# Two alternating accumulators for the attention-times-values product, with a later output copy and a simpler order of matmuls

A Trainium2 kernel in raw Bass, reviewed for correctness before it was run.

## The reference

~~~python
import numpy as np
import jax
import jax.numpy as jnp
def _softmax(x, axis=-1):
    return jax.nn.softmax(x, axis=axis)
def _gelu(x):
    return jax.nn.gelu(x, approximate=True)
def _silu(x):
    return jax.nn.silu(x)
def _sigmoid(x):
    return jax.nn.sigmoid(x)
def _layernorm(x, axis=-1, eps=1e-05):
    m = jnp.mean(x, axis=axis, keepdims=True)
    v = jnp.var(x, axis=axis, keepdims=True)
    return (x - m) / jnp.sqrt(v + eps)
def _scatter_add(tgt, idx, src, axis=0):
    return tgt.at[idx].add(src)
def _segment_sum(src, seg, n):
    return jax.ops.segment_sum(src, seg, n)
kernel_name = 'mk_adaln_d1_jaxref_r4_0b277d'
def setup_inputs(seed: int=0):
    np.random.seed(seed)
    _w = jnp.asarray
    def _L0_attn_setup():
        import jax, jax.numpy as jnp
        import numpy as np
        DIM = 256
        NUM_HEADS = 16
        HEAD_DIM = DIM // NUM_HEADS
        key = jax.random.key(seed)
        ks = jax.random.split(key, 10)
        B, T, D = (2, 512, DIM)
        s = 1.0 / np.sqrt(D)
        inp = {'x': jax.random.normal(ks[0], (B, T, D), dtype=jnp.float32), 'W_q': jax.random.normal(ks[1], (D, D), dtype=jnp.float32) * s, 'b_q': jnp.zeros((D,), dtype=jnp.float32), 'W_k': jax.random.normal(ks[2], (D, D), dtype=jnp.float32) * s, 'b_k': jnp.zeros((D,), dtype=jnp.float32), 'W_v': jax.random.normal(ks[3], (D, D), dtype=jnp.float32) * s, 'b_v': jnp.zeros((D,), dtype=jnp.float32), 'W_o': jax.random.normal(ks[4], (D, D), dtype=jnp.float32) * s, 'b_o': jnp.zeros((D,), dtype=jnp.float32), 'W_s': jax.random.normal(ks[5], (D, D), dtype=jnp.float32) * s}
        return inp
    _L0_attn_in = _L0_attn_setup()
    def _L0_ffn_setup():
        import jax, jax.numpy as jnp
        import numpy as np
        B, S, HID, DFF, E, K = (4, 512, 256, 1024, 8, 512)
        key = jax.random.key(seed)
        ks = jax.random.split(key, 4)
        sc_h = 1.0 / np.sqrt(HID)
        sc_f = 1.0 / np.sqrt(DFF)
        return {'x': jax.random.normal(ks[0], (B, S, HID), jnp.float32), 'router_w': jax.random.normal(ks[1], (HID, E), jnp.float32) * sc_h, 'router_b': jnp.zeros((E,), jnp.float32), 'w1': jax.random.normal(ks[2], (E, HID, DFF), jnp.float32) * sc_h, 'b1': jnp.zeros((E, DFF), jnp.float32), 'w2': jax.random.normal(ks[3], (E, DFF, HID), jnp.float32) * sc_f, 'b2': jnp.zeros((E, HID), jnp.float32)}
    _L0_ffn_in = _L0_ffn_setup()
    _L0_c = _w((lambda *s: np.random.randn(*s).astype(np.float32) * 0.05)(2, 256))
    _L0_wmod = _w((lambda *s: np.random.randn(*s).astype(np.float32) * 0.05)(256, 6 * 256) * 256 ** (-0.5))
    _d = {'L0_attn_x': _L0_attn_in['x'], 'L0_attn_W_q': _L0_attn_in['W_q'], 'L0_attn_b_q': _L0_attn_in['b_q'], 'L0_attn_W_k': _L0_attn_in['W_k'], 'L0_attn_b_k': _L0_attn_in['b_k'], 'L0_attn_W_v': _L0_attn_in['W_v'], 'L0_attn_b_v': _L0_attn_in['b_v'], 'L0_attn_W_o': _L0_attn_in['W_o'], 'L0_attn_b_o': _L0_attn_in['b_o'], 'L0_attn_W_s': _L0_attn_in['W_s'], 'L0_ffn_router_w': _L0_ffn_in['router_w'], 'L0_ffn_router_b': _L0_ffn_in['router_b'], 'L0_ffn_w1': _L0_ffn_in['w1'], 'L0_ffn_b1': _L0_ffn_in['b1'], 'L0_ffn_w2': _L0_ffn_in['w2'], 'L0_ffn_b2': _L0_ffn_in['b2'], 'L0_c': _L0_c, 'L0_wmod': _L0_wmod}
    _x0 = _d['L0_attn_x']
    _d['L0_attn_x'] = jax.random.normal(jax.random.fold_in(jax.random.key(seed), 1), (2, 2048, 256), dtype=_x0.dtype)
    del _x0
    return _d
def reference(L0_attn_x, L0_attn_W_q, L0_attn_b_q, L0_attn_W_k, L0_attn_b_k, L0_attn_W_v, L0_attn_b_v, L0_attn_W_o, L0_attn_b_o, L0_attn_W_s, L0_ffn_router_w, L0_ffn_router_b, L0_ffn_w1, L0_ffn_b1, L0_ffn_w2, L0_ffn_b2, L0_c, L0_wmod):
    def _L0_attn_ref(x, W_q, b_q, W_k, b_k, W_v, b_v, W_o, b_o, W_s):
        import jax, jax.numpy as jnp
        import numpy as np
        DIM = 256
        NUM_HEADS = 16
        HEAD_DIM = DIM // NUM_HEADS
        B, T, D = x.shape
        H, Hd = (NUM_HEADS, HEAD_DIM)
        q = x @ W_q + b_q
        k = x @ W_k + b_k
        v = x @ W_v + b_v
        q = q @ W_s
        q = q.reshape(B, T, H, Hd).transpose(0, 2, 1, 3)
        k = k.reshape(B, T, H, Hd).transpose(0, 2, 1, 3)
        v = v.reshape(B, T, H, Hd).transpose(0, 2, 1, 3)
        scores = jnp.einsum('bhqd,bhkd->bhqk', q, k) / jnp.sqrt(jnp.float32(Hd))
        attn = jax.nn.softmax(scores, axis=-1)
        out = jnp.einsum('bhqk,bhkd->bhqd', attn, v)
        out = out.transpose(0, 2, 1, 3).reshape(B, T, D)
        return out @ W_o + b_o
    def _L0_ffn_ref(x, router_w, router_b, w1, b1, w2, b2):
        import jax, jax.numpy as jnp
        import numpy as np
        B, S, HID, DFF, E, K = (4, 512, 256, 1024, 8, 512)
        b, s, h = x.shape
        xf = x.reshape(-1, h)
        logits = xf @ router_w + router_b
        scores = jax.nn.softmax(logits, axis=-1)
        G, idx = jax.lax.top_k(scores.T, K)
        toks = xf[idx]
        h1 = jax.nn.relu(jnp.einsum('ekh,ehf->ekf', toks, w1) + b1[:, None, :])
        eo = jnp.einsum('ekf,efh->ekh', h1, w2) + b2[:, None, :]
        contrib = (eo * G[..., None]).reshape(-1, h)
        y = jnp.zeros_like(xf).at[idx.reshape(-1)].add(contrib)
        return y.reshape(b, s, h)
    x = L0_attn_x
    mod = (_silu(L0_c) @ L0_wmod).reshape(L0_c.shape[0], 6, 1, -1)
    sa, ca, ga, sb, cb, gb = (mod[:, 0], mod[:, 1], mod[:, 2], mod[:, 3], mod[:, 4], mod[:, 5])
    ga = (2 * (ga >= 0) - 1) * jnp.maximum(jnp.abs(ga), 0.25)
    gb = (2 * (gb >= 0) - 1) * jnp.maximum(jnp.abs(gb), 0.25)
    h = _layernorm(x, axis=-1) * (1 + ca) + sa
    x = x + ga * _L0_attn_ref(h, L0_attn_W_q, L0_attn_b_q, L0_attn_W_k, L0_attn_b_k, L0_attn_W_v, L0_attn_b_v, L0_attn_W_o, L0_attn_b_o, L0_attn_W_s)
    h = _layernorm(x, axis=-1) * (1 + cb) + sb
    x = x + gb * _L0_ffn_ref(h, L0_ffn_router_w, L0_ffn_router_b, L0_ffn_w1, L0_ffn_b1, L0_ffn_w2, L0_ffn_b2)
    return x
_drawn_inputs = setup_inputs
def setup_inputs(seed=0):
    import zlib
    import numpy as np
    out = dict(_drawn_inputs(seed))
    spreads = {'L0_attn_b_q': (0.0, 0.8),
     'L0_attn_b_k': (0.0, 2.0),
     'L0_attn_b_v': (0.0, 0.275),
     'L0_attn_b_o': (0.0, 0.307),
     'L0_ffn_router_b': (0.0, 0.8),
     'L0_ffn_b1': (0.0, 0.8),
     'L0_ffn_b2': (0.0, 0.8)}
    factors = {'L0_attn_W_q': 3.173, 'L0_attn_W_k': 3.078, 'L0_attn_W_v': 2.971, 'L0_attn_W_s': 3.15}
    for name, (base, spread) in spreads.items():
        noise = np.random.default_rng([zlib.crc32(name.encode()), seed]).standard_normal(out[name].shape)
        drawn = base * np.exp(spread * noise) if base else spread * noise
        out[name] = jnp.asarray(drawn.astype(out[name].dtype))
    for name, factor in factors.items():
        out[name] = (out[name] * factor).astype(out[name].dtype)
    return out
~~~

## The kernel before

This version passed the check below.

Parts that the change does not touch are left out, as marked.

~~~python
from contextlib import ExitStack
import concourse.bass as bass
from concourse import mybir
F32 = mybir.dt.float32
BF16 = mybir.dt.bfloat16
F32R = mybir.dt.float32r
I32 = mybir.dt.int32
U32 = mybir.dt.uint32
ALU = mybir.AluOpType
ACT = mybir.ActivationFunctionType
AX = mybir.AxisListType
P = 128
NB = 2
T = 2048
D = 256
KD = D // P
H = 16
HD = D // H
G = NB * H
KT = T // P
NT = NB * KT
CH = 512
CT = CH // P
NCH = T // CH
EPS = 1e-5
SCALE = float(HD) ** -0.5
E = 8
FF = 1024
NF = FF // P
CAP = 512
CC = CAP // P
SPLIT = 3
SCORE_BANKS = 3
PIECES = 2
PAIRS_Q = (0, 0, 1)
PAIRS_K = (0, 1, 0)
KROWS = HD * len(PAIRS_Q)
MROWS = KROWS + PIECES
HALF = 64
NBUF = 3
PAD = 192
HALVES = 2
TH = T // HALVES
UNITS = G * HALVES
STEPS = UNITS * KT
STRIP = TH // 4
QT = TH // P
LEAD = 8
AHEAD = KT + LEAD
EARLY = 3
EARLY_GROUPS = 25
LAG = 3
PTS = 6
HG = D // HD // KD
BITS = 7
PLAIN = 2
TAKEN = 2 * CAP
TOPBIT = 29
# ... lines 59 to 73 left out
def adaln_moe_block(nc, x, w_q, b_q, w_k, b_k, w_v, b_v, w_o, b_o, w_s, router_w, router_b,
                    w1, b1, w2, b2, c, w_mod, out):
    ctx = ExitStack()
    with ctx:
        ctx.enter_context(nc.allow_non_contiguous_dma("small columns of biases"))
        def sb(name, shape, dt=F32):
            return ctx.enter_context(nc.sbuf_tensor(name, shape, dt))
        def sem(name):
            return ctx.enter_context(nc.semaphore(name))
        q_parts = nc.dram_tensor("q_parts", (PIECES, D, NB * T + PAD), F32, kind="Internal").ap()
        k_parts = nc.dram_tensor("k_parts", (PIECES, D, NB * T + PAD), F32, kind="Internal").ap()
        m_dram = nc.dram_tensor("m_rows", (UNITS, PIECES, 2, CH), F32, kind="Internal").ap()
        r_dram = nc.dram_tensor("inverse_sums", (G // HG * HALVES, HG, TH), F32, kind="Internal").ap()
        o_dram = nc.dram_tensor("o_rows", (UNITS, P, STRIP), F32, kind="Internal").ap()
        h2_dram = nc.dram_tensor("h2_rows", (NB * T, D), F32, kind="Internal").ap()
        ps = ctx.enter_context(nc.psum_tensor("ps", [P, 8 * 512], F32))
# ... lines 90 to 110 left out
        qp = sb("qp", [P, NBUF, T // 2], F32R)
        kp = sb("kp", [P, NBUF, T], F32R)
        pt = sb("pt", [P, PTS, TH])
        v_st = sb("v_st", [P, NBUF, KT, 32])
        pmax = sb("pmax", [P, 2, 2 * KT])
        rowmax = sb("rowmax", [P, 32])
        rowmax_t = sb("rowmax_t", [P, 32])
        m_parts = sb("m_parts", [P, 2, PIECES, 32])
        o_sb = sb("o_sb", [P, 2, STRIP])
        sums_c = sb("sums_c", [P, HALVES, TH // HD])
        stage_a = sb("stage_a", [P, 2, CT * D])
# ... lines 122 to 143 left out
        high_made, parts_made = sem("high_made"), sem("parts_made")
        operands_in = [sem(f"operands_in{u}") for u in range(NBUF)]
        maxima_in = [sem(f"maxima_in{i}") for i in range(2)]
        maxima_saved = [sem(f"maxima_saved{i}") for i in range(2)]
# ... lines 148 to 156 left out
        def place_maxima(sp, u):
# ... lines 158 to 163 left out
            for half in range(2):
                at = HALF * half + KROWS
                sp.dma_start(qp[at:at + PIECES, h % NBUF, f * CH:(f + 1) * CH].bitcast(F32),
                             m_dram[u, :, half]).then_inc(maxima_in[u % 2], 16)
        def split_maxima(pool, g, u):
# ... lines 169 to 175 left out
        def fill_group(pe, n, slot):
            u, k = divmod(n, KT)
            h, f = divmod(u, HALVES)
            r, a, c = h % NBUF, f * (QT // 2) + k // NCH, k % NCH
            for half in range(2):
                rows = slice(HALF * half, HALF * half + KROWS)
# ... lines 182 to 184 left out
        def reduce_group(dve, v, n, slot):
            u, k = divmod(n, KT)
            dve.wait_ge(groups_full, n + 1)
            v.reduce_max(pmax[:, u % 2, 2 * k:2 * k + 2], slot.rearrange("p (f t) -> p f t", f=2),
                         AX.X).then_inc(groups_out, 1)
            if k == KT - 1:
                dve.wait_ge(groups_out, n + 1)
                if u > 0:
# ... lines 193 to 201 left out
        xb = with_x.enter_context(nc.sbuf_tensor("xb", [P, NT, D], F32))
        side = xb[:].rearrange("p t d -> p (t d)")
        side_used = 0
        def on_side(rows, *shape):
# ... lines 206 to 211 left out
            spread = " ".join(names)
            return side[0:rows, at:at + n].rearrange(f"p ({spread}) -> p {spread}", **dict(zip(names, shape)))
        wq_sb, ws_sb, wk_sb, wv_sb, wqt, wqs = (on_side(P, KD, D) for _ in range(6))
        wmod_sb = v_all[:].rearrange("p t d -> p (t d)")[:, (NT - 12) * D:].rearrange("p (k n) -> p k n", k=KD)
# ... lines 216 to 237 left out
        PIECE_TILES = ((0, CT), (CT, 2 * CT), (2 * CT, KT), (KT, NT))
        GROUPS_OF = {NCH: ("u3", "t", "v0", "v1")}
# ... lines 240 to 242 left out
        def group_at(n, place):
            if place not in GROUPS_OF.get(n, ()):
                return None
            return sum(len(GROUPS_OF[m]) for m in range(NCH, n)) + GROUPS_OF[n].index(place)
        first_slot = bank(5, 2)
        def unit_bank(n, u):
            return bank(2 + u if n < NCH else 2 + u % 2)
        def v_bank(n, half):
            return bank(6 + half if n < NCH else 4 + 3 * half)
        def unit_bias(u):
            return (bqs_col, bk_col)[u // 2][:, u % 2:u % 2 + 1]
        def stored_by(u, n):
            of_head = (len(PAIRS_Q), 0, 2 * len(PAIRS_K), 0)[u]
            return 16 * (n + of_head * min(n, NCH))
        def project_sp(sp):
            def load_x(j):
# ... lines 259 to 288 left out
            sp.wait_ge(minus_set, 1)
            for u in range(NBUF):
                for half in range(2):
                    at = HALF * half + KROWS
                    sp.dma_start(kp[at:at + PIECES, u, :].bitcast(F32).rearrange("r (c t) -> r c t", t=CH),
                                 minus.unsqueeze(1).broadcast_to([PIECES, NCH, CH])).then_inc(minus_in, 16)
            for n in range(chunks):
                if n == chunks - 1:
                    place_maxima(sp, 0)
                for u in range(4):
                    store_unit(n, u)
                    if n < NCH and u == 0:
                        place_first_queries(n)
                    if n < NCH and u == 2:
                        place_first_keys(n)
                    if n in (NCH, NCH + 1) and u > 0:
                        head = n - NCH + 1
                        if n == NCH and u == 1:
                            for w in range(4):
                                sp.wait_ge(stored[w], stored_by(w, NCH))
                        load_rows(sp, head, slice(head * HD, (head + 1) * HD), slice(0, T), u - 1)
        def project_pool(pool):
            nc.gpsimd.iota(iota_i[:], pattern=[[1, P]], base=P, channel_multiplier=-1).then_inc(iota_done, 1)
            nc.gpsimd.memset(v_st[:, :, :, HD:32], 0.0).then_inc(link_pool_sem, 1)
            pool.wait_ge(link_pool_sem, 1)
            nc.gpsimd.memset(v_st[:, :, :, HD:HD + 1], 1.0).then_inc(link_pool_sem, 1)
            pool.wait_ge(link_pool_sem, 2)
            nc.gpsimd.memset(rowmax[:], 0.0).then_inc(link_pool_sem, 1)
# ... lines 317 to 327 left out
        def project_act(act):
# ... lines 329 to 361 left out
            for n in range(chunks):
# ... lines 363 to 368 left out
                if n < NB:
                    act.wait_ge(gates_full, n + 1)
                    nc.scalar.copy(mod_row[:, n].rearrange("p m d -> p (m d)"), bank(6, 2)).then_inc(gates_out, 1)
                if n + 1 < chunks:
                    modulate(n + 1)
# ... lines 374 to 380 left out
        def project_dve(dve):
# ... lines 382 to 415 left out
            def reduce_at(n, place):
                m = group_at(n, place)
                if m is not None:
                    reduce_group(dve, v, m, first_slot)
            dve.wait_ge(iota_done, 1)
# ... lines 421 to 450 left out
            for n in range(chunks):
# ... lines 452 to 462 left out
                if n == 0:
                    dve.wait_ge(xc_in[2], 16)
                    measure(2 * CT, KT)
                    spread(2)
                    invert_root(2)
                if n == 1:
                    dve.wait_ge(xc_in[3], 16)
                    measure(KT, KT + KT // 2)
                if n == 2:
                    measure(KT + KT // 2, NT)
                    spread(3)
                    invert_root(3)
# ... lines 475 to 481 left out
        def scores(pe, s, half):
            u, kt = divmod(s, KT)
            h, f = divmod(u, HALVES)
            n = s * 2 + half
            if kt == 0 and half == 0:
                pe.wait_ge(maxima_in[u % 2], (u // 2 + 1) * 32)
            if n == 0:
                pe.wait_ge(minus_in, 16 * 2 * NBUF)
            if n == 2:
                pe.wait_ge(low_done, chunks * 4 - 1)
            if n >= SCORE_BANKS:
                pe.wait_ge(scores_out, n - SCORE_BANKS + 1)
            rows = slice(HALF * half, HALF * half + MROWS)
            nc.tensor.matmul(bank(n % SCORE_BANKS), kp[rows, h % NBUF, kt * P:(kt + 1) * P],
                             qp[rows, h % NBUF, f * CH:(f + 1) * CH], start=True, stop=True).then_inc(scores_full, 1)
        def project_pe(pe):
            mm = nc.tensor.matmul
            def turn_chunk(n):
                if n < NCH:
# ... lines 501 to 510 left out
            def unit(n, u):
# ... lines 512 to 515 left out
                for k in range(KD):
                    last = mm(unit_bank(n, u), w[:, k, (u % 2) * P:(u % 2 + 1) * P], h_t[n % 2][:, k, :],
                              start=k == 0, stop=k == KD - 1)
                last.then_inc(unit_full, 1)
            def values(n, half):
# ... lines 521 to 527 left out
                for t in range(2):
                    for k in range(KD):
                        tok = (half * 2 + t) * P
                        last = mm(v_bank(n, half)[:, t * D:(t + 1) * D], h_t[n % 2][:, k, tok:tok + P],
                                  wv_sb[:, k, :], start=k == 0, stop=k == KD - 1)
                last.then_inc(v_full, 1)
            def gates(b):
# ... lines 535 to 537 left out
                for half in range(2):
                    for k in range(KD):
                        last = mm(bank(6 + half), silu_b[:, k, b, :],
                                  wmod_sb[:, k, 2 * D + half * 512:2 * D + (half + 1) * 512],
                                  start=k == 0, stop=k == KD - 1)
                last.then_inc(gates_full, 1)
            def columns(m, which, dst):
                for mt in range(KD):
                    for k in range(KD):
                        at = which * D + mt * P
                        last = mm(dst[:, (m * KD + mt) * NB:(m * KD + mt + 1) * NB], wmod_sb[:, k, at:at + P],
                                  c_t[:, 1, k, :], start=k == 0, stop=k == KD - 1)
                return last
            def group_after(n, place):
                m = group_at(n, place)
                if m is None:
                    return
                if m == 0:
                    pe.wait_ge(stored[0], stored_by(0, NCH))
# ... lines 557 to 569 left out
            for mt in range(KD):
                for m in range(KD):
                    mm(bank(2)[:, mt:mt + 1], ws_sb[:, m, mt * P:(mt + 1) * P], bq_col[:, m:m + 1],
                       start=m == 0, stop=m == KD - 1)
            pe.wait_ge(shift_in, 16)
            pe.wait_ge(silu_done, 1)
            columns(0, 0, bank(3))
            columns(1, 1, bank(3)).then_inc(cols_full, 1)
            pe.wait_ge(wqt_out, 1)
            for i in range(KD):
                for m in range(KD):
                    last = mm(bank(5)[:, i * D:(i + 1) * D], wqt[:, m, i * P:(i + 1) * P], ws_sb[:, m, :],
                              start=m == 0, stop=m == KD - 1)
            last.then_inc(wqs_full, 1)
            turn_chunk(0)
            pe.wait_ge(setup_out, 1)
            pe.wait_ge(w_in, 16 * 4)
            for n in range(chunks):
                pe.wait_ge(ht_ready, n * 2 + 2)
                for u in range(4):
                    unit(n, u)
                    group_after(n, f"u{u}")
                if n < NB:
                    gates(n)
                if n == 2:
                    pe.wait_ge(late_in, 16 * 6)
                    pe.wait_ge(v_out, n * 2)
                    columns(0, 3, bank(6)[:, P:])
                    columns(1, 4, bank(6)[:, P:])
                    nc.tensor.transpose(bank(6)[:, 0:E * NF], b1_rows[:],
                                        ident[0:E * NF, 0:E * NF]).then_inc(late_full, 1)
                if n + 1 < chunks:
                    turn_chunk(n + 1)
                group_after(n, "t")
                for half in range(2):
                    if n == chunks - 1:
                        scores(pe, 0, half)
                    values(n, half)
                    group_after(n, f"v{half}")
        xb_in, xb_ready = [sem(f"xb_in{b}") for b in range(NB)], sem("xb_ready")
        with nc.Block() as block:
            pv_done, acc_out, v_staged = sem("pv_done"), sem("acc_out"), sem("v_staged")
            o_stored = [sem(f"o_stored{i}") for i in range(2)]
            o_in = [sem(f"o_in{f}") for f in range(HALVES)]
            sums_in = [sem(f"sums_in{f}") for f in range(HALVES)]
            inverse_made, inverse_saved = sem("inverse_made"), sem("inverse_saved")
            inverse_in = [sem(f"inverse_in{f}") for f in range(HALVES)]
            normalised = sem("normalised")
            acc = bank(7)[:, 0:STRIP]
            def group_slot(n):
                return bank(5 - 2 * (n % 2), 2)
            def inverse(v, f):
                return v.reciprocal(sums_c[:, f, :], sums_c[:, f, :])
            def load_inverse(sp, k, f):
                at = k * HALVES + f
                sp.wait_ge(inverse_made, at + 1)
                sp.dma_start(r_dram[at].rearrange("h (q c) -> (h q) c", q=HD), sums_c[:, f, :]).then_inc(inverse_saved, 16)
                sp.wait_ge(inverse_saved, at * 16 + 16)
                for h in range(HG):
                    sp.dma_start(inv[h * HD:(h + 1) * HD, f * TH:(f + 1) * TH],
                                 r_dram[at, h].partition_broadcast(HD)).then_inc(inverse_in[f], 16)
            def normalise(g, k, f):
                part = ao[:, k, f * TH:(f + 1) * TH]
                return g.tensor_tensor(part, part, inv[:, f * TH:(f + 1) * TH], ALU.mult)
            @block.sync
            def _(sp):
                project_sp(sp)
                def load_next(g):
                    sp.wait_ge(scores_full, (g + 1) * HALVES * KT * 2)
                    if g == 0:
                        for w in range(4):
                            sp.wait_ge(stored[w], stored_by(w, chunks))
                    h = g + NBUF
                    for r in range(len(PAIRS_Q)):
                        load_rows(sp, h % NBUF, slice((h % H) * HD, (h % H + 1) * HD), slice((h // H) * T, (h // H + 1) * T), r)
                def store_output(u):
                    sp.wait_ge(acc_out, u + 1)
                    sp.dma_start(o_dram[u], o_sb[:, u % 2, :]).then_inc(o_stored[u % 2], 16)
                def load_output(u):
                    g, f = divmod(u, HALVES)
                    rows = slice((g % HG) * HD, (g % HG + 1) * HD)
                    cols = slice(f * TH, (f + 1) * TH)
                    strips = o_dram[u].rearrange("(j r) c -> r j c", r=32)
                    sp.wait_ge(o_stored[u % 2], (u // 2 + 1) * 16)
                    sp.dma_start(ao[rows, g // HG, cols].rearrange("r (j c) -> r j c", c=STRIP),
                                 strips[0:HD]).then_inc(o_in[f], 16)
                    if g >= HG:
                        sp.wait_ge(inverse_saved, ((g // HG - 1) * HALVES + f + 1) * 16)
                    for j in range(4):
                        at = (g % HG) * HD + 4 * j
                        sp.dma_start(sums_c[at:at + 4, f, :],
                                     strips[HD, j].rearrange("(q c) -> q c", q=4)).then_inc(sums_in[f], 16)
                def finish_group(u):
                    h, f = divmod(u, HALVES)
# ... lines 664 to 666 left out
                for u in range(UNITS):
# ... lines 668 to 676 left out
                    if u in (2, 4):
                        b = u // 2 - 1
                        sp.dma_start(xb[:, b * KT:(b + 1) * KT, :],
                                     x[b].rearrange("(t p) d -> p t d", p=P)).then_inc(xb_in[b], 16)
                    if u > 1 and (u - 2) // HALVES % HG == HG - 1:
                        finish_group(u - 2)
                    if u % HALVES and u // HALVES + NBUF < G:
                        load_next(u // HALVES)
                finish_group(UNITS - 2)
# ... lines 686 to 688 left out
            def _(pool):
                project_pool(pool)
                def stage_v(h, r):
                    nc.gpsimd.tensor_copy(v_st[:, r, :, 0:HD],
                                          v_all[:, (h // H) * KT:(h // H + 1) * KT, (h % H) * HD:(h % H + 1) * HD]).then_inc(v_staged, 1)
                def restage_v(h):
                    pool.wait_ge(pv_done, (h - NBUF + 1) * HALVES * KT)
                    stage_v(h, h % NBUF)
                g = nc.gpsimd
                def normalise_part(k, f):
                    pool.wait_ge(o_in[f], (k + 1) * HG * 16)
                    pool.wait_ge(inverse_in[f], (k + 1) * HG * 16)
                    normalise(g, k, f).then_inc(normalised, 1)
                pool.wait_ge(v_out, NCH * 2)
                pool.wait_ge(late_in, 16 * 6)
                pool.wait_ge(gates_out, NB)
                for h in range(NBUF):
                    stage_v(h, h)
                link = links["pool"] = Link(pool, link_pool_sem)
                link.base = 3
                sign, size = (stage_b[:, j, 0:NB * D].rearrange("p (b d) -> p b d", b=NB) for j in range(2))
                for m in (0, 3):
                    gates = mod_row[:, :, m, :]
                    link(g.tensor_scalar(sign, gates, 0.0, 2.0, ALU.is_ge, ALU.mult))
                    link(g.tensor_scalar(sign, sign, -1.0, None, ALU.add))
                    link(g.tensor_tensor(size, gates, sign, ALU.mult))
                    link(g.tensor_scalar(size, size, 0.25, None, ALU.max))
                    link(g.tensor_tensor(gates, size, sign, ALU.mult))
                link(g.tensor_scalar(mod_row[:, :, 2, :], mod_row[:, :, 2, :], 1.0, None, ALU.add))
                for b in range(NB):
                    ga = mod_row[:, b, 0, :]
                    link(g.tensor_tensor(wog[:, b], wo_sb, ga.unsqueeze(1).broadcast_to([P, KD, D]), ALU.mult))
                    link(g.tensor_tensor(gbo[:, b, :], bo_row, ga, ALU.mult))
                link.base, link.n = link.base + link.n, 0
                for u in range(1, UNITS):
                    split_maxima(pool, g, u)
                    if 6 <= u < 6 + 2 * NB:
                        b, half = (u - 6) // 2, KT // 2
                        t = (u - 6) * half
                        pool.wait_ge(xb_in[b], 16)
                        g.tensor_tensor(xb[:, t:t + half, :], xb[:, t:t + half, :],
                                        gbo[:, b:b + 1, :].broadcast_to([P, half, D]), ALU.add).then_inc(xb_ready, 1)
                    if u % HALVES == 0 and u // HALVES - 1 + NBUF < G:
                        restage_v(u // HALVES - 1 + NBUF)
                    done, f = divmod(u - 3, HALVES)
                    if u > 2 and done % HG == HG - 1:
                        normalise_part(done // HG, f)
            @block.scalar
            def _(act):
                project_act(act)
                def take_output(u):
                    act.wait_ge(pv_done, (u + 1) * KT)
                    if u > 1:
                        act.wait_ge(o_stored[u % 2], (u // 2) * 16)
                    nc.scalar.copy(o_sb[:, u % 2, :], acc).then_inc(acc_out, 1)
                for s in range(STEPS):
                    if s % KT == LAG - 1 and s > KT:
                        take_output(s // KT - 1)
                    if s in (0, 2):
                        act.wait_ge(v_full, chunks * 2 - 2 + s)
                    if s in (1, 3, 4, 5):
                        w = (2, 3, 0, 1)[(1, 3, 4, 5).index(s)]
                        act.wait_ge(stored[w], stored_by(w, chunks))
                    if s >= PTS:
                        act.wait_ge(pv_done, s - PTS + 1)
                    for half in range(2):
                        n = s * 2 + half
                        act.wait_ge(scores_full, n + 1)
                        nc.scalar.activation(pt[:, s % PTS, half * CH:(half + 1) * CH], bank(n % SCORE_BANKS),
                                             ACT.Exp, scale=SCALE).then_inc(scores_out, 1)
                take_output(UNITS - 1)
            @block.vector
            def _(dve):
                project_dve(dve)
                v = nc.vector
                def invert(u):
                    h, f = divmod(u, HALVES)
                    dve.wait_ge(sums_in[f], (h + 1) * 64)
                    inverse(v, f).then_inc(inverse_made, 1)
                for n in range(EARLY_GROUPS, STEPS):
                    u, k = divmod(n, KT)
                    done = u - 3
                    if k == AHEAD % KT and done >= 0 and done // HALVES % HG == HG - 1:
                        invert(done)
                    reduce_group(dve, v, n, group_slot(n))
                invert(UNITS - 2)
            @block.tensor
            def _(pe):
                project_pe(pe)
                mm = nc.tensor.matmul
                def next_group(n):
                    u, k = divmod(n, KT)
                    h, f = divmod(u, HALVES)
                    r = h % NBUF
                    if f == 0 and k == 0:
                        pe.wait_ge(operands_in[r], (h // NBUF + (r > 0)) * 16 * loads_of_head)
                    if n == EARLY_GROUPS:
                        pe.wait_ge(low_done, chunks * 4)
                        pe.wait_ge(v_out, chunks * 2 - 1)
                    pe.wait_ge(groups_out, n - 1)
                    fill_group(pe, n, group_slot(n))
                def weigh(s):
                    u, kt = divmod(s, KT)
                    h = u // HALVES
                    if kt == 0:
                        pe.wait_ge(v_staged, h + 1)
                        pe.wait_ge(v_out, chunks * 2)
                        if u > 0:
                            pe.wait_ge(acc_out, u)
                    pe.wait_ge(scores_out, (s + 1) * 2)
                    for j in range(4):
                        last = mm(acc[32 * j:32 * (j + 1), :], v_st[:, h % NBUF, kt, :],
                                  pt[:, s % PTS, j * STRIP:(j + 1) * STRIP], start=kt == 0, stop=kt == KT - 1)
                    last.then_inc(pv_done, 1)
                next_group(EARLY_GROUPS)
                for s in range(1, EARLY):
                    for half in range(2):
                        scores(pe, s, half)
                group = EARLY_GROUPS + 1
                for s in range(EARLY, STEPS):
                    first = (s - LAG) % KT == 0
                    if not first or s == EARLY:
                        weigh(s - LAG)
                    scores(pe, s, 0)
                    if first and s > EARLY:
                        weigh(s - LAG)
                    if group < STEPS:
                        next_group(group)
                        group += 1
                    scores(pe, s, 1)
                    if group < AHEAD + s + 1 and s % 2 == 0 and group < STEPS:
                        next_group(group)
                        group += 1
                for s in range(STEPS - LAG, STEPS):
                    weigh(s)
        h2_t = pt[:, 1:4:2, :].rearrange("p s (k t) -> p s k t", k=KD)
        ao_c = stage_a[:].rearrange("p s (t d) -> p s t d", d=D)
        xn2 = stage_b[:].rearrange("p s (t d) -> p s t d", d=D)
        h2_c = pt[:, 0:4:2, :].rearrange("p s (t d) -> p s t d", d=D)
        w_slots = v_all[:].rearrange("p t d -> p (t d)").rearrange("p (s n) -> p s n", s=2)
        w1_sb = [w_slots[:, s, 0:KD * FF].rearrange("p (k f) -> p k f", k=KD) for s in range(2)]
        w2_sb = [w_slots[:, s, KD * FF:].rearrange("p (f d) -> p f d", f=NF) for s in range(2)]
        w1_v = w1.rearrange("e (k p) f -> e p k f", p=P)
        w2_v = w2.rearrange("e (f p) d -> e p f d", p=P)
        w1_h = [kp[:, s, :].rearrange("p (k f) -> p k f", k=KD) for s in range(2)]
        weights_in = [sem(f"weights_in{s}") for s in range(2)]
        w1_high, w1_low = sem("w1_high"), sem("w1_low")
        def take_w1_high(act, e):
            act.wait_ge(weights_in[e % 2], e // 2 * 32 + 32)
            nc.scalar.copy(w1_h[e % 2], w1_sb[e % 2]).then_inc(w1_high, 1)
        out_stored = sem("out_stored")
        h2_stored = [sem(f"h2_stored{p}") for p in range(2)]
        h2_ready, xn2_ready, rows_turned = (sem(n) for n in ("h2_ready", "xn2_ready", "rows_turned"))
        y_full, y_out = sem("y_full"), sem("y_out")
        h2_turned, h2t_ready, l_full, l_out = sem("h2_turned"), sem("h2t_ready"), sem("l_full"), sem("l_out")
        var2_done, root2_done = sem("var2_done"), sem("root2_done")
        b_of = lambda n: slice(n // NCH, n // NCH + 1)
        with nc.Block() as block:
            @block.sync
            def _(sp):
                for par in range(2):
                    sp.sem_inc(h2_stored[par], 16)
                for e in range(2):
                    sp.dma_start(w1_sb[e], w1_v[e]).then_inc(weights_in[e], 16)
                    sp.dma_start(w2_sb[e], w2_v[e]).then_inc(weights_in[e], 16)
                for n in range(chunks):
                    if n == 2:
                        sp.wait_ge(normalised, G // HG * HALVES - 2)
                        load_inverse(sp, G // HG - 1, 1)
                    rows = slice(n * CT, (n + 1) * CT)
                    sp.wait_ge(y_out, n * 2 + 4)
# ... lines 860 to 872 left out
            def _(act):
# ... lines 874 to 879 left out
                def take_rows(n, par):
                    act.wait_ge(rows_turned, n + 1)
                    act.wait_ge(h2_stored[par], n // 2 * 16 + 16)
                    for half in range(2):
                        nc.scalar.copy(h2_c[:, par, 2 * half:2 * half + 2, :],
                                       bank(half).rearrange("p (t d) -> p t d", d=D)).then_inc(h2_ready, 1)
                def root(n, par):
# ... lines 887 to 942 left out
            def _(pe):
                mm = nc.tensor.matmul
                pe.sem_inc(y_full, 4)
                pe.sem_inc(h2_turned, 2)
# ... lines 947 to 956 left out
                def project(n):
                    if n >= NCH and n % 2 == 0:
                        pe.wait_ge(normalised, (G // HG - 1) * HALVES + (n - NCH) // 2 + 1)
                    for half in range(2):
                        pe.wait_ge(y_out, n * 2 + half + 1)
                        for t in range(2):
                            at = (n % NCH) * CH + (half * 2 + t) * P
                            for k in range(KD):
                                last = mm(bank(2 + half)[:, t * D:(t + 1) * D], ao[:, n // NCH * KD + k, at:at + P],
                                          wog[:, n // NCH, k, :], start=k == 0, stop=k == KD - 1)
                        last.then_inc(y_full, 1)
                def route(n, par):
                    pe.wait_ge(h2t_ready, n * 2 + 4)
                    pe.wait_ge(l_out, n + 1)
                    for t in range(CT):
                        for k in range(KD):
                            last = mm(bank(6 + par)[:, t * E:(t + 1) * E], h2_t[:, par, k, t * P:(t + 1) * P],
                                      rw_sb[:, k, :], start=k == 0, stop=k == KD - 1)
                    last.then_inc(l_full, 1)
# ... lines 976 to 995 left out
        with ExitStack() as s2:
            def sb2(name, shape, dt=F32):
                return s2.enter_context(nc.sbuf_tensor(name, shape, dt))
# ... lines 999 to 1047 left out
            with nc.Block() as block:
# ... lines 1049 to 1084 left out
                def _(dve):
# ... lines 1086 to 1101 left out
                    def probe(rounds, last=False):
                        v.tensor_scalar(above[:], by_row[:].rearrange("p a b -> p (a b)"), cand[:].bitcast(F32), None,
                                        ALU.is_ge, ALU.add, accum_out=count[:]).then_inc(counted, 1)
                        base = cand
                        if not last:
                            link(v.tensor_scalar(half_bit[:], bit[:], 0.5, None, ALU.mult))
                            v.tensor_tensor(with_next[:], cand[:], half_bit[:], ALU.bitwise_xor)
                            base = with_next
                        dve.wait_ge(totalled, rounds + 1)
                        link(v.tensor_scalar(flip[:], bank(1)[:, 0:1], float(CAP), bit[:], ALU.is_lt, ALU.mult))
                        if not last:
                            v.tensor_scalar(bit[:], bit[:], 0.5, None, ALU.mult)
                        link(v.tensor_tensor(cand[:], base[:], flip[:], ALU.bitwise_xor))
# ... lines 1115 to 1153 left out
                def _(pe):
                    mm = nc.tensor.matmul
                    pe.wait_ge(score_done, 1)
                    for i in range(2):
# ... lines 1158 to 1160 left out
                    with pe.Fori(0, (TOPBIT + 1) // (BITS + 1)) as i:
                        for j in range(BITS + 1):
                            pe.wait_ge(counted, i * (BITS + 1) + (j + 1))
                            mm(bank(1)[:, 0:1], same[:], count[:], start=True, stop=True).then_inc(totalled, 1)
                    for j in range((TOPBIT + 1) // (BITS + 1) * (BITS + 1), TOPBIT + 1):
                        pe.wait_ge(counted, j + 1)
                        mm(bank(1)[:, 0:1], same[:], count[:], start=True, stop=True).then_inc(totalled, 1)
                    pe.wait_ge(masks_done, 1)
                    for m in range(2):
# ... lines 1170 to 1174 left out
                    for j, mask in enumerate((masks[:, 1], sel[:])):
                        pe.wait_ge(prefix_in, j + 1)
                        if j == 0:
                            pe.wait_ge(consts, 1)
                            mm(bank(3)[:, 0:E], ones_bf[:], n_gt[:], start=True, stop=True)
                        mm(bank(4 + j)[:, 0:E * NT], ones_bf[:], flat(ahead[:]), start=True, stop=False)
                        mm(bank(4 + j)[:, 0:E * NT], below[:], flat(mask), start=False, stop=True).then_inc(prefix_out, 1)
            gather_at = sb2("gather_at", [P, 2, CC], U32)
            scatter_at = sb2("scatter_at", [P, 2, CC], U32)
# ... lines 1184 to 1200 left out
            with nc.Block() as block:
# ... lines 1202 to 1238 left out
                def _(act):
                    act.sem_inc(hid_out, 2)
                    def take_tokens_high(e, par):
                        act.wait_ge(tok_turned, e + 1)
                        for k in range(KD):
                            nc.scalar.copy(tok_h[:, par, k, :], bank(k)).then_inc(tok_high, 1)
                    def take_list(n):
                        act.wait_ge(listed, n * 4 + 6)
                        nc.scalar.copy(list_t[:], bank(6)[:, 0:P]).then_inc(list_out, 1)
                    take_list(0)
                    take_list(1)
# ... lines 1250 to 1262 left out
                def _(dve):
# ... lines 1264 to 1266 left out
                    def take_tokens(e, par):
                        if e < PLAIN:
                            dve.wait_ge(tok_turned, e + 1)
                            for k in range(KD):
                                v.tensor_copy(tok_f[e][:, k, :], bank(k)).then_inc(tok_out, 1)
                            return
                        for k in range(KD):
                            dve.wait_ge(tok_high, (e - PLAIN) * KD + k + 1)
# ... lines 1275 to 1294 left out
                    def body(e, i, par, more):
# ... lines 1296 to 1306 left out
                        link(last)
                        if more or par == 0:
                            take_tokens(e + 1, 1 - par)
                        if more:
# ... lines 1311 to 1385 left out
_INS = ["L0_attn_x", "L0_attn_W_q", "L0_attn_b_q", "L0_attn_W_k", "L0_attn_b_k", "L0_attn_W_v", "L0_attn_b_v",
        "L0_attn_W_o", "L0_attn_b_o", "L0_attn_W_s", "L0_ffn_router_w", "L0_ffn_router_b", "L0_ffn_w1", "L0_ffn_b1",
        "L0_ffn_w2", "L0_ffn_b2", "L0_c", "L0_wmod"]
def kernel(**inputs):
# ... lines 1390 to 1394 left out
    for name in _INS:
        a = np.ascontiguousarray(inputs[name])
        arrays[name] = a
        args.append(nc.dram_tensor(name, a.shape, mybir.dt.from_np(a.dtype), kind="ExternalInput").ap())
    out = nc.dram_tensor("y", (NB, T, D), F32, kind="ExternalOutput").ap()
# ... lines 1400 to 1402 left out
~~~

## The change

The accumulator of P·V becomes a pair of 256-column regions in PSUM bank 7, chosen by the parity of the unit, so that the TensorEngine can begin the next unit before the ScalarEngine has copied out the last one. The wait on `acc_out` is relaxed by one unit, and the copy moves two steps later, to a point where its matmuls should already have finished. The special order for the first `weigh` of a unit is then no longer needed, so every step runs `weigh(s - LAG)` before its scores.

~~~diff
--- before.py
+++ after.py
@@ -614,9 +614,10 @@
             sums_in = [sem(f"sums_in{f}") for f in range(HALVES)]
             inverse_made, inverse_saved = sem("inverse_made"), sem("inverse_saved")
             inverse_in = [sem(f"inverse_in{f}") for f in range(HALVES)]
             normalised = sem("normalised")
-            acc = bank(7)[:, 0:STRIP]
+            def acc(u):
+                return bank(7)[:, u % 2 * STRIP:(u % 2 + 1) * STRIP]
             def group_slot(n):
                 return bank(5 - 2 * (n % 2), 2)
             def inverse(v, f):
                 return v.reciprocal(sums_c[:, f, :], sums_c[:, f, :])
@@ -739,11 +740,11 @@
                 def take_output(u):
                     act.wait_ge(pv_done, (u + 1) * KT)
                     if u > 1:
                         act.wait_ge(o_stored[u % 2], (u // 2) * 16)
-                    nc.scalar.copy(o_sb[:, u % 2, :], acc).then_inc(acc_out, 1)
+                    nc.scalar.copy(o_sb[:, u % 2, :], acc(u)).then_inc(acc_out, 1)
                 for s in range(STEPS):
-                    if s % KT == LAG - 1 and s > KT:
+                    if s % KT == LAG + 1 and s > KT:
                         take_output(s // KT - 1)
                     if s in (0, 2):
                         act.wait_ge(v_full, chunks * 2 - 2 + s)
                     if s in (1, 3, 4, 5):
@@ -792,27 +793,23 @@
                     h = u // HALVES
                     if kt == 0:
                         pe.wait_ge(v_staged, h + 1)
                         pe.wait_ge(v_out, chunks * 2)
-                        if u > 0:
-                            pe.wait_ge(acc_out, u)
+                        if u > 1:
+                            pe.wait_ge(acc_out, u - 1)
                     pe.wait_ge(scores_out, (s + 1) * 2)
                     for j in range(4):
-                        last = mm(acc[32 * j:32 * (j + 1), :], v_st[:, h % NBUF, kt, :],
+                        last = mm(acc(u)[32 * j:32 * (j + 1), :], v_st[:, h % NBUF, kt, :],
                                   pt[:, s % PTS, j * STRIP:(j + 1) * STRIP], start=kt == 0, stop=kt == KT - 1)
                     last.then_inc(pv_done, 1)
                 next_group(EARLY_GROUPS)
                 for s in range(1, EARLY):
                     for half in range(2):
                         scores(pe, s, half)
                 group = EARLY_GROUPS + 1
                 for s in range(EARLY, STEPS):
-                    first = (s - LAG) % KT == 0
-                    if not first or s == EARLY:
-                        weigh(s - LAG)
+                    weigh(s - LAG)
                     scores(pe, s, 0)
-                    if first and s > EARLY:
-                        weigh(s - LAG)
                     if group < STEPS:
                         next_group(group)
                         group += 1
                     scores(pe, s, 1)
~~~

## The check

The check is the build for the chip, then a run in the instruction-level simulator with its race detector on. The run must end, and the outputs must be finite and agree with the reference within bounds. The ways it can end:

A. it passes
B. a data race: two accesses to the same memory (SBUF, PSUM or DRAM) that nothing orders, a PSUM bank conflict among them
C. a semaphore race: a wait that different increments can meet, or an increment or clear that is not ordered with a wait and can change what the wait sees
D. deadlock or hang: instructions wait on each other for ever, whether the build finds the cycle, the simulator stops, or the run times out
E. NaN or inf turns up in an output or on the way
F. wrong values: finite, but they differ from the reference by more than the check allows
G. a read of memory that was never written or still holds another tile's data, or an access out of bounds
H. the build refuses the kernel: no space, an operand or instruction that the hardware rules do not allow, or a check of the builder such as low-precision accumulation
I. the chip stops the program with an error

## The review, before the run

Constants: `KT` = 16, `TH` = 1024, `STRIP` = 256, `LAG` = 3, `PTS` = 6, `UNITS` = 64, `SCORE_BANKS` = 3. Let B = 16(u+1) be the first step of unit u+1.

**Bank 7: least trust.** `acc(u)` returns columns 0:256 or 256:512 of `bank(7)`. Both halves are the same 2 KiB bank on all four quadrants. The words are disjoint, but the PSUM page of the Trainium skill says a TensorE write and a ScalarE read collide per bank and quadrant, even on disjoint columns. The question is therefore whether anything keeps `take_output(u)` apart from the `weigh` calls of unit u+1.

- Before the change, `pe.wait_ge(acc_out, u)` held the next unit's first `weigh` until the copy had finished. No write to bank 7 could meet the read.
- Now `pe.wait_ge(acc_out, u - 1)` lets unit u+1 start once `take_output(u-1)` is done. That protects the words only.
- ACT reaches `take_output(u)` at step B+4, after the exponentials of B+3. Those waited for `scores(B+3)`, which PE issues after `weigh(B)`. So `weigh(B)` comes before the copy.
- `weigh(B+1)` opens PE iteration B+4. Its waits are `scores_out >= (B+2)*2`, which the exponentials of B+1 satisfy, and none names this copy. ACT's copy waits for `pv_done >= B`, which covers only `weigh(B-1)`. The two are unordered.
- `weigh(B+2)` opens iteration B+5, after `scores(B+4, 1)`, which needs only the first exponential of B+3. It is also unordered with the copy.
- `weigh(B+3)` follows `scores(B+5, 1)`, which needs an exponential of B+4. ACT issues that after the copy, so it is ordered.

Two `weigh` calls, eight fp32 matmuls into all four quadrants of bank 7, can therefore run during the copy. The overlap is likely in time. After the first exponential of B+3, ACT has about 0.5 µs of work before the copy. In that window PE issues `scores(B+4, 1)`, perhaps a group, and `weigh(B+2)`. If PE is the slower engine, `weigh(B+1)` is in flight instead. This recurs for u = 0 to 62. Moving the copy from `LAG - 1` to `LAG + 1` places it among these writes. Elsewhere in the attention loop each consumer has its own banks: scores 0–2, groups 3–4 and 5–6, accumulator 7.

**Accumulation bits: safe.** `start=kt == 0` clears the bits of the whole bank on each quadrant, the other half included. Unit u's group has already stopped by then, and its data stays readable. `values` already relies on this with two groups per bank.

**Words of one half: safe.** Unit u+2 reuses unit u's half after `acc_out >= u+1`, which is exactly `take_output(u)`.

**Deadlock: none found.** `take_output(u)` needs `weigh(B-1)`, issued in PE iteration B+2, before ACT needs `scores(B+3)`. `weigh(B)` needs only a copy from about one unit earlier. PE's last `acc_out` wait is 62, met by `take_output(61)` at step 996. `take_output(62)` runs at 1012, and the final one follows the loop.

**`pt` slots: safe.** ACT still waits for `pv_done >= s - PTS + 1`; at B+4 that is B-1, already met.

**`o_sb`: safe.** The waits on `o_stored[u % 2]` are unchanged, and stores start only after `acc_out`.

**Bank 7 handover from the projection: safe.** `pe.wait_ge(v_out, chunks * 2)` covers both halves.

**Shapes: fine.** Each output is 32 by 256 in one bank, and the two halves end at column 512.

**Semaphores: fine.** `acc_out` and `pv_done` keep one producer each and the same totals.

**Numerics: unchanged.** The order of the sums within a unit is the same.

Only the shared bank remains open, and no line closes it. It could pass only if the detector looks at words rather than banks.

A 0.14, B 0.78, C 0.01, D 0.02, E 0.01, F 0.02, G 0.01, H 0.005, I 0.005

Forecast: B.

## The result

The version failed with a data race.

~~~text
PsumBankConflict: PSUM bank conflict (core 0): Activation READ(ps) and the earlier PE WRITE(ps) both use PSUM bank 7, partitions 0-31, and nothing orders them: the earlier instruction is PE instruction #426 and engine Activation is only synchronized with PE instructions through #425. Two engines may not access one 2048-byte PSUM bank within the same 32-partition quadrant at the same time, reads included and whether or not their bytes overlap (here partitions 0-31 on PE and 0-127 on Activation): the bank is one single-ported RAM per partition and the hardware does not arbitrate. On trn2 the NEFF runs to completion and NRT reports TRAINIUM_NC_ERROR_TYPE_PSUM_COLLISION (NRT_EXEC_COMPLETED_WITH_ERR, code 1004), a colliding read can return corrupted data and a colliding Activation or DVE write is mostly dropped; measured for every pairing of a PE write, an Activation read or write and a DVE read or write in one block, clean across quadrants and across banks. Order the two with a semaphore wait, or put them on different banks. (neuron-cc's scheduler fences such pairs, in a pass concourse does not run; Tile serializes the accesses to each PSUM bank.)
Prior Instruction I-10999 :  PE Matmult wait:S[scores_out]>=36 out=[dt.float32@ps_set+3840:[[4096, 32], [1, 256]]] in=[dt.float32@pt_set+5120:[[6144, 128], [1, 256]], dt.float32@v_st_set+32:[[1536, 128], [1, 32]]] start_tensor_calc=False stop_tensor_calc=False tile_size=(128, 32) tile_position=(0, 0) 
Current Instruction I-2458 : ACT TensorCopy wait:S[pv_done]>=16 out=[dt.float32@o_sb_set:[[512, 128], [1, 256]]] in=[dt.float32@ps_set+3584:[[4096, 128], [1, 256]]]  update:S[acc_out]++1
Prior Instruction Traceback:
  File
~~~

## The repair

A later version passed the same check. Against the failing version:

~~~diff
--- before.py
+++ after.py
@@ -609,20 +609,19 @@
         xb_in, xb_ready = [sem(f"xb_in{b}") for b in range(NB)], sem("xb_ready")
         with nc.Block() as block:
             pv_done, acc_out, v_staged = sem("pv_done"), sem("acc_out"), sem("v_staged")
             o_stored = [sem(f"o_stored{i}") for i in range(2)]
             o_in = [sem(f"o_in{f}") for f in range(HALVES)]
             sums_in = [sem(f"sums_in{f}") for f in range(HALVES)]
             inverse_made, inverse_saved = sem("inverse_made"), sem("inverse_saved")
             inverse_in = [sem(f"inverse_in{f}") for f in range(HALVES)]
             normalised = sem("normalised")
-            def acc(u):
-                return bank(7)[:, u % 2 * STRIP:(u % 2 + 1) * STRIP]
+            acc = bank(7)[:, 0:STRIP]
             def group_slot(n):
                 return bank(5 - 2 * (n % 2), 2)
             def inverse(v, f):
                 return v.reciprocal(sums_c[:, f, :], sums_c[:, f, :])
             def load_inverse(sp, k, f):
                 at = k * HALVES + f
                 sp.wait_ge(inverse_made, at + 1)
                 sp.dma_start(r_dram[at].rearrange("h (q c) -> (h q) c", q=HD), sums_c[:, f, :]).then_inc(inverse_saved, 16)
                 sp.wait_ge(inverse_saved, at * 16 + 16)
@@ -735,21 +734,21 @@
                     if u > 2 and done % HG == HG - 1:
                         normalise_part(done // HG, f)
             @block.scalar
             def _(act):
                 project_act(act)
                 def take_output(u):
                     act.wait_ge(pv_done, (u + 1) * KT)
                     if u > 1:
                         act.wait_ge(o_stored[u % 2], (u // 2) * 16)
-                    nc.scalar.copy(o_sb[:, u % 2, :], acc(u)).then_inc(acc_out, 1)
+                    nc.scalar.copy(o_sb[:, u % 2, :], acc).then_inc(acc_out, 1)
                 for s in range(STEPS):
-                    if s % KT == LAG + 1 and s > KT:
+                    if s % KT == LAG - 1 and s > KT:
                         take_output(s // KT - 1)
                     if s in (0, 2):
                         act.wait_ge(v_full, chunks * 2 - 2 + s)
                     if s in (1, 3, 4, 5):
                         w = (2, 3, 0, 1)[(1, 3, 4, 5).index(s)]
                         act.wait_ge(stored[w], stored_by(w, chunks))
                     if s >= PTS:
                         act.wait_ge(pv_done, s - PTS + 1)
                     for half in range(2):
@@ -788,37 +787,41 @@
                         pe.wait_ge(v_out, chunks * 2 - 1)
                     pe.wait_ge(groups_out, n - 1)
                     fill_group(pe, n, group_slot(n))
                 def weigh(s):
                     u, kt = divmod(s, KT)
                     h = u // HALVES
                     if kt == 0:
                         pe.wait_ge(v_staged, h + 1)
                         pe.wait_ge(v_out, chunks * 2)
-                        if u > 1:
-                            pe.wait_ge(acc_out, u - 1)
+                        if u > 0:
+                            pe.wait_ge(acc_out, u)
                     pe.wait_ge(scores_out, (s + 1) * 2)
                     for j in range(4):
-                        last = mm(acc(u)[32 * j:32 * (j + 1), :], v_st[:, h % NBUF, kt, :],
+                        last = mm(acc[32 * j:32 * (j + 1), :], v_st[:, h % NBUF, kt, :],
                                   pt[:, s % PTS, j * STRIP:(j + 1) * STRIP], start=kt == 0, stop=kt == KT - 1)
                     last.then_inc(pv_done, 1)
                 next_group(EARLY_GROUPS)
                 for s in range(1, EARLY):
                     for half in range(2):
                         scores(pe, s, half)
                 group = EARLY_GROUPS + 1
                 for s in range(EARLY, STEPS):
-                    weigh(s - LAG)
+                    first = (s - LAG) % KT == 0 and s > EARLY
+                    if not first:
+                        weigh(s - LAG)
                     scores(pe, s, 0)
                     if group < STEPS:
                         next_group(group)
                         group += 1
                     scores(pe, s, 1)
+                    if first:
+                        weigh(s - LAG)
                     if group < AHEAD + s + 1 and s % 2 == 0 and group < STEPS:
                         next_group(group)
                         group += 1
                 for s in range(STEPS - LAG, STEPS):
                     weigh(s)
         h2_t = pt[:, 1:4:2, :].rearrange("p s (k t) -> p s k t", k=KD)
         ao_c = stage_a[:].rearrange("p s (t d) -> p s t d", d=D)
         xn2 = stage_b[:].rearrange("p s (t d) -> p s t d", d=D)
         h2_c = pt[:, 0:4:2, :].rearrange("p s (t d) -> p s t d", d=D)
~~~

## Why

**The fault.** The change gave each unit one half of `bank(7)` by parity: `return bank(7)[:, u % 2 * STRIP:(u % 2 + 1) * STRIP]`. The words are disjoint, but both halves lie in one 2 KiB bank and each reaches all four quadrants. At the same time `pe.wait_ge(acc_out, u)` became `pe.wait_ge(acc_out, u - 1)`, guarded by `if u > 1`. That wait was what kept the next unit's matmuls away from bank 7 until the copy had read it.

**Reading the message.**
- The ACT copy has `wait:S[pv_done]>=16` and reads `ps_set+3584`. Since 3584 = 7·512, this is `acc(0)`, so the instruction is the copy in `take_output(0)`.
- The PE matmul has `wait:S[scores_out]>=36`. From `(s + 1) * 2` = 36, s = 17.
- Its other operands agree. `ps_set+3840` is 256 columns into bank 7, so `acc(1)`; `pt_set+5120` is slot 5 = 17 % 6; `v_st_set+32` is head slot 0, `kt` = 1. Partitions 0-31 make it the j = 0 matmul of `weigh(17)`.

**Why nothing orders them.** `s % KT == LAG + 1` puts `take_output(0)` at s = 20 on ACT. ACT's last waits on PE before it are for the scores of step 19. PE's iteration 19 is odd, so no second group follows `scores(pe, s, 1)`; the next matmul in PE order is the first of `weigh(17)`. This fits "only synchronized with PE instructions through #425", with the write at #426. In the other direction, `weigh(17)` itself waits only for the exponentials through step 17, and `scores(19, 1)` before it for none later than the first exponential of step 18. `weigh(16)` belongs to unit 1, so `if u > 1` gives it no `acc_out` wait at all.

**The repair.** The line that removes the race is `pe.wait_ge(acc_out, u)` under `if u > 0`. PE issues in order, so once `weigh(16)` waits for `acc_out` to reach 1, every later write to bank 7 follows the completed copy. In the other direction, `take_output` already waits for the last `weigh` of its unit. The same holds at every unit boundary. This is a cure by completion semaphores; it does not hide the pair from the checker.

That wait cannot simply be put into the failing version. There PE would stop at `weigh(16)`, which opens iteration 19 ahead of `scores(19, 0)`. ACT would stop on the scores of step 19, before it reaches the copy at step 20. Each would wait for the other. By the code, either of two repair lines avoids this: `LAG - 1`, which moves the copy to step 18, or the new order that issues the first `weigh` of a unit after `scores(pe, s, 1)`. The repair has both; neither was run alone on the failing version (the older passing version has `LAG - 1` with a third order).

Going back to a single `acc` is not needed against the race. With the full wait, two halves would also be ordered (not run), but would buy nothing. The new order differs from the older passing version, where the first `weigh` came after `scores(pe, s, 0)`. It changes what PE issues before it may stall, not the safety of bank 7.

**Not settled.** The report shows missing order, not how many cycles the two would overlap. It shows one pair only; by the code `weigh(18)` is equally unordered with this copy, and the pattern returns at later units. No timings are shown for any version.

## On a chip

Yes, whenever the two overlap in time: the Trainium skill's PSUM page reports a TensorE write against a ScalarE read in one bank and quadrant as a measured collision on trn2, even on disjoint columns. The run ends with status 1004 and the copied accumulator can hold wrong data, which would go into the attention output. How often they would overlap here is not shown.

## The review in hindsight

The review was right, and for the reason the tool gave. The deciding step was to count the semaphores from both sides instead of stopping at disjoint columns: "Its waits are `scores_out >= (B+2)*2`, which the exponentials of B+1 satisfy, and none names this copy." With B = 16 that is the reported `scores_out` wait of 36, and `weigh(B+1)` is the reported `weigh(17)`.

It also separated what the relaxed wait still guards, the words of one half, from what it no longer guards, the bank. It set `weigh(B)` aside as ordered through the scores, which agrees with ACT being synchronized up to the instruction just before the reported write.

The timing remark, "about 0.5 µs of work", is an estimate that no run supports, but the forecast did not need it. No step of the argument is contradicted by the result.

## What to carry to other kernels

When one PSUM accumulator is split into two alternating halves, check that the halves lie in different banks, or at least different quadrants; disjoint columns of one bank do not let TensorE write while another engine reads. When such a split comes with a relaxed wait, list what the old wait protected: here it guarded the bank as well as the words. Before putting a wait back, check it against the position of the instruction that meets it, since moving a copy later can turn the restored wait into a cycle.
